# Software-pipelined vector work in the scores and aggregate stages, a split accumulator, and the matching output-stage changes

A Trainium2 kernel in raw Bass, reviewed for correctness before it was run.

## The reference

~~~python
import numpy as np
import jax
import jax.numpy as jnp
def _softmax(x, axis=-1):
    return jax.nn.softmax(x, axis=axis)
def _gelu(x):
    return jax.nn.gelu(x, approximate=True)
def _silu(x):
    return jax.nn.silu(x)
def _sigmoid(x):
    return jax.nn.sigmoid(x)
def _layernorm(x, axis=-1, eps=1e-05):
    m = jnp.mean(x, axis=axis, keepdims=True)
    v = jnp.var(x, axis=axis, keepdims=True)
    return (x - m) / jnp.sqrt(v + eps)
def _scatter_add(tgt, idx, src, axis=0):
    return tgt.at[idx].add(src)
def _segment_sum(src, seg, n):
    return jax.ops.segment_sum(src, seg, n)
kernel_name = 'mk_gnn_resnorm_d1_gnn_r8_62e729'
def setup_inputs(seed: int=0):
    np.random.seed(seed)
    _w = jnp.asarray
    def _rec_inputs():
        import jax
        import jax.numpy as jnp
        _gk = jax.random.key(seed)
        x = 7.22e-05 + 1 * jax.random.normal(jax.random.fold_in(_gk, 1), (6250, 256), jnp.float32)
        src = jax.random.randint(jax.random.fold_in(_gk, 2), (200000,), 0, 6250, jnp.int32)
        dst = jnp.minimum((6250 * jax.random.uniform(jax.random.fold_in(_gk, 3), (200000,)) ** 2.0).astype(jnp.int32), 49999)
        _o = jnp.argsort(dst, stable=True)
        src = src[_o]
        dst = dst[_o]
        edge_attr_5 = jax.random.uniform(jax.random.fold_in(_gk, 11), (200000, 5), jnp.float32, 0.0, 99.9996)
        node_type_19 = jax.random.randint(jax.random.fold_in(_gk, 13), (6250,), 0, 19, jnp.int32)
        return (x, src, dst, edge_attr_5, node_type_19)
    x, src, dst, edge_attr_5, node_type_19 = _rec_inputs()
    def _L0_gnn_setup():
        import jax, jax.numpy as jnp
        import numpy as np
        N = 4096
        E = 16384
        IN = 256
        OUT = 256
        TD = 32
        H = 4
        T = 19
        PROJ = OUT - 2 * TD
        DK = (OUT - TD) // H
        SQRT_DK = float(np.sqrt(DK))
        LN_EPS = 1e-05
        def time_emb(t, w, b):
            return jnp.cos(jnp.log(t + 1.0)[:, None] * w[None, :] + b[None, :])
        def typed_linear(x, W, b, node_type):
            out = jnp.zeros((x.shape[0], W.shape[2]), x.dtype)
            for t in range(W.shape[0]):
                out = jnp.where((node_type == t)[:, None], x @ W[t] + b[t], out)
            return out
        def seg_softmax(att, idx, n):
            m = jax.ops.segment_max(att, idx, num_segments=n)
            e = jnp.exp(att - m[idx])
            s = jax.ops.segment_sum(e, idx, num_segments=n)
            return e / (s[idx] + 1e-16)
        key = jax.random.key(seed)
        ks = jax.random.split(key, 8)
        x = jax.random.normal(ks[0], (N, IN), jnp.float32)
        node_type = jax.random.randint(ks[1], (N,), 0, T, jnp.int32)
        edge_index = jax.random.randint(ks[2], (2, E), 0, N, jnp.int32)
        times = jax.random.uniform(ks[3], (E, 3), jnp.float32, 0.0, 100.0)
        edge_attr = jnp.concatenate([times, node_type[edge_index[0]][:, None].astype(jnp.float32), node_type[edge_index[1]][:, None].astype(jnp.float32)], axis=1)
        s = 0.02
        Wk = jax.random.normal(ks[4], (T, IN, PROJ), jnp.float32) * s
        Wq = jax.random.normal(ks[5], (T, IN, PROJ), jnp.float32) * s
        Wv = jax.random.normal(ks[6], (T, IN, PROJ), jnp.float32) * s
        bk = jnp.zeros((T, PROJ), jnp.float32)
        bq = jnp.zeros((T, PROJ), jnp.float32)
        bv = jnp.zeros((T, PROJ), jnp.float32)
        Wa = jax.random.normal(ks[7], (T, 2 * OUT, IN), jnp.float32) * s
        ba = jnp.zeros((T, IN), jnp.float32)
        gamma = jnp.ones((T, IN), jnp.float32)
        beta = jnp.zeros((T, IN), jnp.float32)
        w_time = jnp.asarray(1.0 / 10 ** np.linspace(0, 1.5, TD), jnp.float32)
        b_time = jnp.zeros((TD,), jnp.float32)
        return dict(x=x, node_type=node_type, edge_index=edge_index, edge_attr=edge_attr, Wk=Wk, bk=bk, Wq=Wq, bq=bq, Wv=Wv, bv=bv, Wa=Wa, ba=ba, gamma=gamma, beta=beta, w_time=w_time, b_time=b_time)
    _L0_gnn_all = _L0_gnn_setup()
    _L0_gnn_in = {k: v for k, v in _L0_gnn_all.items() if k in ('Wk', 'bk', 'Wq', 'bq', 'Wv', 'bv', 'Wa', 'ba', 'gamma', 'beta', 'w_time', 'b_time')}
    del _L0_gnn_all
    return {'x': x, 'src': src, 'dst': dst, 'edge_attr_5': edge_attr_5, 'node_type_19': node_type_19, 'L0_gnn_Wk': _L0_gnn_in['Wk'], 'L0_gnn_bk': _L0_gnn_in['bk'], 'L0_gnn_Wq': _L0_gnn_in['Wq'], 'L0_gnn_bq': _L0_gnn_in['bq'], 'L0_gnn_Wv': _L0_gnn_in['Wv'], 'L0_gnn_bv': _L0_gnn_in['bv'], 'L0_gnn_Wa': _L0_gnn_in['Wa'], 'L0_gnn_ba': _L0_gnn_in['ba'], 'L0_gnn_gamma': _L0_gnn_in['gamma'], 'L0_gnn_beta': _L0_gnn_in['beta'], 'L0_gnn_w_time': _L0_gnn_in['w_time'], 'L0_gnn_b_time': _L0_gnn_in['b_time']}
def reference(x, src, dst, edge_attr_5, node_type_19, L0_gnn_Wk, L0_gnn_bk, L0_gnn_Wq, L0_gnn_bq, L0_gnn_Wv, L0_gnn_bv, L0_gnn_Wa, L0_gnn_ba, L0_gnn_gamma, L0_gnn_beta, L0_gnn_w_time, L0_gnn_b_time):
    import jax
    import jax.numpy as jnp
    def _L0_gnn_ref(x, node_type, edge_index, edge_attr, Wk, bk, Wq, bq, Wv, bv, Wa, ba, gamma, beta, w_time, b_time):
        import jax, jax.numpy as jnp
        import numpy as np
        N = 4096
        E = 16384
        IN = 256
        OUT = 256
        TD = 32
        H = 4
        T = 19
        PROJ = OUT - 2 * TD
        DK = (OUT - TD) // H
        SQRT_DK = float(np.sqrt(DK))
        LN_EPS = 1e-05
        def time_emb(t, w, b):
            return jnp.cos(jnp.log(t + 1.0)[:, None] * w[None, :] + b[None, :])
        def typed_linear(x, W, b, node_type):
            out = jnp.zeros((x.shape[0], W.shape[2]), x.dtype)
            for t in range(W.shape[0]):
                out = jnp.where((node_type == t)[:, None], x @ W[t] + b[t], out)
            return out
        def seg_softmax(att, idx, n):
            m = jax.ops.segment_max(att, idx, num_segments=n)
            e = jnp.exp(att - m[idx])
            s = jax.ops.segment_sum(e, idx, num_segments=n)
            return e / (s[idx] + 1e-16)
        row, col = (edge_index[0], edge_index[1])
        n = x.shape[0]
        K = typed_linear(x, Wk, bk, node_type)
        Q = typed_linear(x, Wq, bq, node_type)
        V = typed_linear(x, Wv, bv, node_type)
        e0 = time_emb(edge_attr[:, 0], w_time, b_time)
        e1 = time_emb(edge_attr[:, 1], w_time, b_time)
        e2 = time_emb(edge_attr[:, 2], w_time, b_time)
        def edge_msgs(Kn, Qn, Vn, ek, eq):
            k = jnp.concatenate([Kn, ek], axis=1).reshape(-1, H, DK)
            q = jnp.concatenate([Qn, eq], axis=1).reshape(-1, H, DK)
            att = jnp.einsum('ehd,ed->eh', k, q.sum(axis=1)) / SQRT_DK
            v = jnp.concatenate([Vn, ek], axis=1).reshape(-1, H, DK)
            return (att, v)
        att, v = edge_msgs(K[row], Q[col], V[row], e1, e2)
        att_i, v_i = edge_msgs(K[col], Q[row], V[col], e2, e1)
        att = seg_softmax(att, col, n)
        att_i = seg_softmax(att_i, row, n)
        res = (v * att[:, :, None]).reshape(-1, H * DK)
        res = jnp.concatenate([res, e0], axis=1)
        res_i = (v_i * att_i[:, :, None]).reshape(-1, H * DK)
        res_i = jnp.concatenate([res_i, e0], axis=1)
        agg = jax.ops.segment_sum(res, col, num_segments=n) + jax.ops.segment_sum(res_i, row, num_segments=n)
        h = jnp.concatenate([agg, agg], axis=1)
        o = typed_linear(h, Wa, ba, node_type)
        y = o + x
        mu = y.mean(axis=-1, keepdims=True)
        var = y.var(axis=-1, keepdims=True)
        yn = (y - mu) / jnp.sqrt(var + LN_EPS)
        return yn * gamma[node_type] + beta[node_type]
    edge_index = jnp.stack([src, dst])
    x = _layernorm(x + _L0_gnn_ref(x, node_type_19, edge_index, edge_attr_5, L0_gnn_Wk, L0_gnn_bk, L0_gnn_Wq, L0_gnn_bq, L0_gnn_Wv, L0_gnn_bv, L0_gnn_Wa, L0_gnn_ba, L0_gnn_gamma, L0_gnn_beta, L0_gnn_w_time, L0_gnn_b_time), axis=-1)
    return x
_drawn_inputs = setup_inputs
def setup_inputs(seed=0):
    import zlib
    import numpy as np
    out = dict(_drawn_inputs(seed))
    spreads = {'L0_gnn_bk': (0.0, 0.8),
     'L0_gnn_bq': (0.0, 0.8),
     'L0_gnn_bv': (0.0, 0.8),
     'L0_gnn_ba': (0.0, 0.8),
     'L0_gnn_gamma': (1.0, 0.2),
     'L0_gnn_beta': (0.0, 0.1),
     'L0_gnn_b_time': (0.0, 0.1)}
    factors = {'L0_gnn_Wk': 8.0, 'L0_gnn_Wq': 8.0, 'L0_gnn_Wv': 8.0}
    for name, (base, spread) in spreads.items():
        noise = np.random.default_rng([zlib.crc32(name.encode()), seed]).standard_normal(out[name].shape)
        drawn = base * np.exp(spread * noise) if base else spread * noise
        out[name] = jnp.asarray(drawn.astype(out[name].dtype))
    for name, factor in factors.items():
        out[name] = (out[name] * factor).astype(out[name].dtype)
    return out
~~~

## The kernel before

This version passed the check below.

Parts that the change does not touch are left out, as marked.

~~~python
import math
from contextlib import ExitStack
import numpy as np
import concourse.bass as bass
from concourse import mybir
F32 = mybir.dt.float32
BF16 = mybir.dt.bfloat16
I32 = mybir.dt.int32
ALU = mybir.AluOpType
ACT = mybir.ActivationFunctionType
AX = mybir.AxisListType.X
P = 128
MAGIC = 12582912.0
LOW = -1.0e38
PAD_LO = 128.0
LN_EPS = 1e-05
class Sizes:
    def __init__(self, x, dst, Wk, Wa, w_time):
        self.N, self.IN = x.shape
        self.E = dst.shape[0]
        self.T, _, self.PROJ = Wk.shape
        self.TD = w_time.shape[0]
# ... lines 23 to 53 left out
class Scope:
# ... lines 55 to 57 left out
    def sb(self, name, shape, dt=F32):
        return self.ctx.enter_context(self.nc.sbuf_tensor(f"{self.tag}_{name}", shape, dt))
    def pb(self, name, shape=(P, 512), dt=F32):
        return self.ctx.enter_context(self.nc.psum_tensor(f"{self.tag}_{name}", list(shape), dt))
    def sem(self, name):
        self.held.append(self.nc.alloc_semaphore(f"{self.tag}_{name}"))
# ... lines 64 to 89 left out
def project(nc, k, S, x, ntype, Wk, bk, Wq, bq, Wv, bv, table):
    H, DK, PROJ, T, KC = S.H, S.DK, S.PROJ, S.T, S.KC
    TAIL = PROJ - (H - 1) * DK
    WN = 2 * PROJ + DK
    with ExitStack() as ctx:
        s = Scope(nc, ctx, "proj")
        W = s.sb("W", [P, KC, T, WN])
        Wqr = s.sb("Wqr", [P, KC, T, PROJ])
        B = s.sb("B", [T, WN])
# ... lines 99 to 186 left out
        def _(act):
            def tile(o, rows, n):
                act.wait_ge(s_xT, n + 1)
                nc.scalar.activation(xT[:, :, 0:rows], pT[:, 0:KC * P].rearrange("p (c n) -> p c n", c=KC)[:, :, 0:rows], ACT.Copy).then_inc(s_xTc, 1)
                act.wait_ge(s_p, n + 1)
                act.wait_ge(s_kv, 16 * n)
                nc.scalar.activation(k.qs[0:rows, bass.ds(o * DK, DK)], pP[0:rows, 2 * PROJ:WN], ACT.Copy)
                nc.scalar.activation(kv[0:rows, :], pP[0:rows, 0:2 * PROJ], ACT.Copy).then_inc(s_pc, 1)
            act.wait_ge(s_wq, 1)
            if full:
# ... lines 197 to 204 left out
def sort_edges(nc, k, S, src, dst, edge_attr, recs):
    CT, CE, REST, SG, NO, NT, REC = S.CT, S.CE, S.REST, S.SG, S.NO, S.NT, S.REC
    NG = CT // SG
# ... lines 208 to 222 left out
def count_owners(nc, k, S, src, dst, edge_attr, recs, raw, own, piece, ea, inval, ramp_hi, oh_lo, oh_hi, tri, sel, base):
    CT, CE, REST, SG, NO, NT, REC = S.CT, S.CE, S.REST, S.SG, S.NO, S.NT, S.REC
    NG = CT // SG
    TC = -(-NT // 4)
    assert TC <= 512
    with ExitStack() as ctx:
# ... lines 229 to 265 left out
        @block.gpsimd
        def _(pool):
            link, _ = chain(pool, s_prep)
            link(nc.gpsimd.iota(ramp_ti[:], pattern=[[1, NT]], base=0, channel_multiplier=0))
# ... lines 270 to 281 left out
        def _(dve):
# ... lines 283 to 296 left out
            with dve.Fori(0, NG // 2) as i:
                for par in range(2):
                    dve.wait_ge(s_h, 2 * i + par)
                    one_hots(nc, S, k, oh_lo, oh_hi, piece, ramp_hi, par, (2 * i + par) * SG).then_inc(s_oh, 1)
            dve.wait_ge(s_h, NG + 1)
            nc.vector.tensor_copy(hs[:, 0, :], pH[0][:, 0:NO])
            link(nc.vector.tensor_copy(hs[:, 1, :], pH[1][:, 0:NO]))
            nc.vector.tensor_copy(junk[:], pH[1][:, 0:NO]).then_inc(s_hc, 1)
            for d in range(2):
# ... lines 306 to 316 left out
                nc.vector.tensor_scalar(ge[:], ramp_ti[:], stc[0:NO, d:d + 1], None, ALU.is_ge).then_inc(s_oc, 1)
                dve.wait_ge(s_ot, d + 1)
                for n in range(4):
                    w = min(TC, NT - n * TC)
# ... lines 321 to 323 left out
        def _(pe):
            pe.wait_ge(s_c, 4)
            nc.tensor.matmul(pH[0][:, 0:NO], zero[:], zero[:, 0:NO], start=True, stop=True)
            nc.tensor.matmul(pH[1][:, 0:NO], zero[:], zero[:, 0:NO], start=True, stop=True).then_inc(s_h, 1)
            with pe.Fori(0, NG // 2) as i:
                for par in range(2):
                    pe.wait_ge(s_oh, 2 * i + par + 1)
                    for d in range(2):
                        for t in range(SG):
# ... lines 333 to 336 left out
            for d in range(2):
                pe.wait_ge(s_hc, d + 1)
                nc.tensor.matmul(pO[0][:, 0:NO], triT[:], hs[:, d, :], start=True, stop=True)
                nc.tensor.matmul(pO[1][:, 0:NO], ones[:], hs[:, d, :], start=True, stop=True).then_inc(s_o, 1)
                pe.wait_ge(s_oc, d + 1)
                for n in range(4):
                    w = min(TC, NT - n * TC)
                    last = nc.tensor.matmul(pO[n][0:1, 0:w], ones[0:NO, 0:1], ge[:, n * TC:n * TC + w], start=True, stop=True)
                last.then_inc(s_ot, 1)
def place_edges(nc, k, S, recs, raw, own, piece, ea, inval, ramp_hi, oh_lo, oh_hi, tri, sel, base):
    CT, SG, NO, NT, REC = S.CT, S.SG, S.NO, S.NT, S.REC
    NG, Q = CT // SG, S.SG // 4
    with ExitStack() as ctx:
# ... lines 350 to 376 left out
        def _(act):
            act.wait_ge(s_addr, 1)
            for d in range(2):
                act.wait_ge(s_cnt[d], 1)
                nc.scalar.activation(cur[:, d, :], pC[d][:, 0:NO], ACT.Copy).then_inc(s_cur[d], 1)
            with act.Fori(0, NG // 2) as i:
                for par in range(2):
# ... lines 384 to 387 left out
                    nc.scalar.activation(own_g[:, par], own[:, :, bass.ds(g * SG, SG)], ACT.Copy)
                    nc.scalar.activation(piece_g[:, par, 0:4 * SG].rearrange("p (d a t) -> p d a t", d=2, a=2), piece[:, :, :, bass.ds(g * SG, SG)], ACT.Copy).then_inc(s_stage, 1)
                    for d in range(2):
                        e = ea[:, bass.ds(g * SG, SG), :]
# ... lines 392 to 398 left out
                    act.wait_ge(s_rowp, g + 1)
                    nc.scalar.activation(rows[:], pT[0:64, 0, :], ACT.Copy).then_inc(s_rows, 1)
                    for q in range(Q):
                        n = Q * g + q
                        act.wait_ge(s_tps, n + 1)
                        nc.scalar.activation(t_lo[:], pT[:], ACT.Copy).then_inc(s_tlo, 1)
                        for t in range(4):
                            for d in range(2):
                                act.wait_ge(s_cnt[d], 4 * n + t + 2)
                                nc.scalar.activation(cur[:, d, :], pC[d][:, 0:NO], ACT.Copy).then_inc(s_cur[d], 1)
        @block.tensor
        def _(pe):
            for d in range(2):
                nc.tensor.matmul(pC[d][:, 0:NO], k.ident[:], base[:, d, :], start=True, stop=True).then_inc(s_cnt[d], 1)
            with pe.Fori(0, NG // 2) as i:
                for par in range(2):
# ... lines 415 to 418 left out
                    pe.wait_ge(s_rows, g + 1)
                    pe.wait_ge(s_oh, g + 1)
                    for q in range(Q):
                        n = Q * g + q
# ... lines 423 to 434 left out
                        for t in range(4):
                            for d in range(2):
# ... lines 437 to 439 left out
                                nc.tensor.matmul(pC[d][:, 0:NO], oh_lo[:, par, d, :, 4 * q + t], oh_hi[:, par, d, :, 4 * q + t],
                                                 start=False, stop=True, skip_group_check=True).then_inc(s_cnt[d], 1)
                        last.then_inc(s_l, 1)
        @block.vector
        def _(dve):
            nc.vector.memset(piece_g[:], 0.0).then_inc(s_addr, 1)
            nc.vector.memset(slot[:], 0.0).then_inc(s_selr, 1)
            PER = 2 * 5
            with dve.Fori(0, NG // 2) as i:
                link, n_link = chain(dve, s_link, i * PER)
                for par in range(2):
                    g = 2 * i + par
                    dve.wait_ge(s_l, Q * g)
                    one_hots(nc, S, k, oh_lo, oh_hi, piece, ramp_hi, par, g * SG).then_inc(s_oh, 1)
                    dve.wait_ge(s_stage, 2 * g + 1)
                    for q in range(Q):
# ... lines 456 to 465 left out
                        nc.vector.tensor_tensor(prod[:, q % 2].rearrange("p (t d) o -> p t d o", d=2),
                                                pL[q % 2][:, 0:8 * NO].rearrange("p (t d o) -> p t d o", t=4, d=2),
                                                oh_hi[:, par, :, :, 4 * q:4 * q + 4].rearrange("p d o t -> p t d o"),
                                                ALU.mult).then_inc(s_selr, 1)
                        dve.wait_ge(s_selr, n + 2)
                        last = nc.vector.tensor_reduce(found[:, par, :, 4 * q:4 * q + 4].rearrange("p d t -> p t d"),
# ... lines 472 to 481 left out
        @block.gpsimd
        def _(pool):
            with pool.Fori(0, NG // 2) as i:
                for par in range(2):
                    pool.wait_ge(s_stage, 4 * i + 2 * par + 2)
                    pool.wait_ge(s_addr, 2 * i + par + 2)
                    pool.sem_inc(s_turn, 1)
                    for d in range(2):
# ... lines 490 to 493 left out
            for par in range(2):
                pool.wait_ge(s_scat[par], (NG // 2) * 32 * SG)
def gather(nc, k, S, d, rec_d, table, spill, keys, att_d, w_time, b_time):
    NT, G, DK, PROJ, TD, H, REC, VW, ROW, NB = S.NT, S.G, S.DK, S.PROJ, S.TD, S.H, S.REC, S.VW, S.ROW, S.NB
    F3 = 3 * TD
    HF = G // 2 * F3
    QC = DK - TD
    with ExitStack() as ctx:
# ... lines 502 to 516 left out
        with ExitStack() as ctx2:
# ... lines 518 to 531 left out
            def _(act):
                for n, bs in enumerate(loads):
                    act.wait_ge(s_t, n + 1)
                    if n >= 2:
                        act.wait_ge(s_o, 16 * (n - 1))
                    nc.scalar.activation(attT[:, n % 2, 0:len(bs), :], pA[n % 2][:, 0:len(bs), :], ACT.Copy).then_inc(s_c, 1)
            @block.sync
            def _(sp):
# ... lines 540 to 546 left out
def prepare(nc, k, S, s, d, rec_d, keys, w_time, b_time, rec, lo_i, blk, wb, bq, key, keyT, att, pT):
    NT, G, TD, REC, NB = S.NT, S.G, S.TD, S.REC, S.NB
    F3 = 3 * TD
    NK = NB * 32 // P + (NB * 32 % P > 0)
# ... lines 551 to 553 left out
    def _(sp):
        sp.dma_start(rec[:], rec_d.rearrange("(p c) f -> p c f", p=P)).then_inc(s_r, 16)
        sp.dma_start(wb[:, 0:TD], w_time.unsqueeze(0)).then_inc(s_w, 16)
        sp.dma_start(wb[:, TD:2 * TD], b_time.unsqueeze(0)).then_inc(s_w, 16)
        sp.wait_ge(s_blk, 1)
        for t in range(G):
            for word, col in ((0, 1), (1, 0), (2, 2)):
                sp.dma_start(blk[t * REC + word:t * REC + word + 1, t * F3 + col * TD:t * F3 + (col + 1) * TD], wb[:, 0:TD]).then_inc(s_w, 16)
            sp.dma_start(blk[t * REC + 3:t * REC + 4, t * F3:(t + 1) * F3], bq[:]).then_inc(s_w, 16)
        for n in range(NK):
            w = min(P, NB * 32 - n * P)
            sp.wait_ge(s_c, n + 1)
            sp.dma_start(keys[n * P:n * P + w, :], keyT[0:w, n, :]).then_inc(s_ko, 16)
        sp.wait_ge(s_ko, 16 * NK)
        sp.wait_ge(s_w, 32 + 64 * G)
    @block.vector
    def _(dve):
        link, _ = chain(dve, s_dve)
        link(nc.vector.memset(blk[:], 0.0))
        dve.wait_ge(s_w, 32)
        link(nc.vector.tensor_scalar(wb[:, 0:2 * TD], wb[:, 0:2 * TD], 1.0 / (2 * math.pi), None, ALU.mult))
        nc.vector.tensor_scalar(bq[:].rearrange("p (a b) -> p a b", a=3), bc(wb[:, TD:2 * TD], 1, 3), 0.25, None, ALU.add).then_inc(s_blk, 1)
        link(nc.vector.memset(key[:], -1.0))
        nc.vector.memset(att[:], 0.0)
        dve.wait_ge(s_r, 16)
        link(nc.vector.tensor_copy(key[:, 0:NT], rec[:, :, 3]))
        nc.vector.tensor_scalar(rec[:, :, 3], rec[:, :, 3], 0.0, 1.0, ALU.mult, ALU.add).then_inc(s_key, 1)
        link(nc.vector.tensor_copy(lo_i[:], key[:, 0:NT]))
        link(nc.vector.tensor_scalar(lo_i[:], lo_i[:], P - 1, None, ALU.bitwise_and))
# ... lines 583 to 585 left out
    def _(pe):
        pe.wait_ge(s_key, 1)
        for n in range(NK):
            w = min(P, NB * 32 - n * P)
            if n:
                pe.wait_ge(s_c, n)
            nc.tensor.transpose(pT[0:w, 0, :], key[:, n * P:n * P + w], k.ident[:]).then_inc(s_t, 1)
    @block.scalar
    def _(act):
# ... lines 595 to 597 left out
        for n in range(NK):
            w = min(P, NB * 32 - n * P)
            act.wait_ge(s_t, n + 1)
            nc.scalar.activation(keyT[0:w, n, :], pT[0:w, 0, :], ACT.Copy).then_inc(s_c, 1)
def scores(nc, k, S, s, d, table, spill, rec, blk, att):
    NT, G, DK, PROJ, TD, H, REC, VW, ROW = S.NT, S.G, S.DK, S.PROJ, S.TD, S.H, S.REC, S.VW, S.ROW
    F3 = 3 * TD
    HG = G // 2
    QC = DK - TD
    NI = NT // (2 * G)
# ... lines 608 to 631 left out
    @block.gpsimd
    def _(pool):
        with pool.Fori(0, NI) as i:
            for h in range(2):
                pool.wait_ge(s_idx, 2 * i + h + 1)
                pool.wait_ge(s_att, 2 * i + h)
                pool.wait_ge(s_v[h], 32 * i)
                pool.sem_inc(s_turn, 1)
                for t in range(G):
                    nc.gpsimd.indirect_dma_start(row[h][:, t, 0:2 * PROJ], None, table,
                                                 bass.IndirectOffsetOnAxis(idx[h][:, t:t + 1], 0)).then_inc(s_g[h], 16)
    @block.sync
    def _(sp):
        with sp.Fori(0, NI) as i:
            for h in range(2):
                t0 = i * 2 * G + h * G
                sp.wait_ge(s_g[h], 16 * G * (i + 1))
                sp.dma_start(spill[:, bass.ds(t0, G), 0:PROJ], row[h][:, :, 0:PROJ]).then_inc(s_v[h], 16)
                sp.wait_ge(s_sin, 2 * i + h + 1)
                sp.dma_start(spill[:, bass.ds(t0, G), PROJ:VW], row[h][:, :, 2 * PROJ:ROW]).then_inc(s_v[h], 16)
        for h in range(2):
            sp.wait_ge(s_v[h], 32 * NI)
    @block.scalar
    def _(act):
        act.wait_ge(s_att, 2)
        with act.Fori(0, NI) as i:
            for h in range(2):
                n = 2 * i + h
                t0 = n * G
                act.wait_ge(s_g[h], 16 * G * i)
                nc.scalar.activation(idx[h][:], word4[:, bass.ds(t0, G), 4], ACT.Copy).then_inc(s_idx, 1)
                act.wait_ge(s_lt, n)
                nc.scalar.activation(logs[h][:, 0:G * REC], rec[:, bass.ds(t0, G), :].rearrange("p t f -> p (t f)"), ACT.Copy).then_inc(s_lg, 1)
                act.wait_ge(s_lt, n + 1)
                nc.scalar.activation(logT[h][:], pX[0:G * REC, 0:P], ACT.Copy).then_inc(s_ltc, 1)
                for u in range(2):
                    act.wait_ge(s_u[u], n + 1)
                    act.wait_ge(s_fr[u], n)
                    nc.scalar.activation(turns[:, u], pU[u][:], ACT.Copy, bias=MAGIC).then_inc(s_tu[u], 1)
                act.wait_ge(s_ot, n + 1)
                act.wait_ge(s_q, n)
                nc.scalar.activation(ohT[h][:], pO[:], ACT.Copy).then_inc(s_otc, 1)
                act.wait_ge(s_fr[1], n + 1)
                act.wait_ge(s_v[h], 32 * i)
                act.wait_ge(s_att, n)
                nc.scalar.activation(row[h][:, :, 2 * PROJ:ROW], frac[h][:, :, 0:2 * TD], ACT.Sin, scale=-2 * math.pi)
                nc.scalar.activation(eq[h][:], frac[h][:, :, 2 * TD:F3], ACT.Sin, scale=-2 * math.pi).then_inc(s_sin, 1)
    @block.tensor
    def _(pe):
        with pe.Fori(0, NI) as i:
            for h in range(2):
# ... lines 683 to 688 left out
                pe.wait_ge(s_ltc, n)
                nc.tensor.transpose(pX[:, 0:P], logs[h][:], k.ident[:]).then_inc(s_lt, 1)
                pe.wait_ge(s_ltc, n + 1)
                for u in range(2):
                    pe.wait_ge(s_fr[u], n)
                    nc.tensor.matmul(pU[u][:].rearrange("p t f -> p (t f)"), logT[h][:], blk[:, u * HG * F3:(u + 1) * HG * F3],
                                     start=True, stop=True).then_inc(s_u[u], 1)
                pe.wait_ge(s_oh, n + 1)
                pe.wait_ge(s_otc, n)
                for t in range(G):
                    last = nc.tensor.transpose(pO[:, t, :], oh[h][:, :, t], k.ident_b[:])
                last.then_inc(s_ot, 1)
                pe.wait_ge(s_otc, n + 1)
                pe.wait_ge(s_att, n)
                for t in range(G):
                    last = nc.tensor.matmul(pQ[h][:, t, :], ohT[h][:, t, :], k.qs[:, bass.ds(tiles[t] * DK, DK)], start=True, stop=True)
                last.then_inc(s_q, 1)
    @block.vector
    def _(dve):
        nc.vector.memset(logs[0][:], 0.0).then_inc(s_att, 1)
        nc.vector.memset(logs[1][:], 0.0).then_inc(s_att, 1)
        PER = 4
        with dve.Fori(0, NI) as i:
            link, n_link = chain(dve, s_link, i * PER)
            for h in range(2):
                n = 2 * i + h
                t0 = n * G
                dve.wait_ge(s_ot, n)
                nc.vector.tensor_tensor(oh[h][:], bc(k.lo[d][:, bass.ds(t0, G)], 1, P), k.ramp16[:, :, 0:G], ALU.is_equal).then_inc(s_oh, 1)
                dve.wait_ge(s_sin, n)
                for u in range(2):
                    dve.wait_ge(s_tu[u], n + 1)
                    nc.vector.scalar_tensor_tensor(out=frac[h][:, u * HG:(u + 1) * HG, :], in0=turns[:, u], scalar=MAGIC, in1=pU[u][:],
                                                   op0=ALU.subtract, op1=ALU.subtract).then_inc(s_fr[u], 1)
                dve.wait_ge(s_q, n + 1)
                dve.wait_ge(s_sin, n + 1)
                link(nc.vector.tensor_tensor(pQ[h][:, :, QC:DK], pQ[h][:, :, QC:DK], eq[h][:], ALU.add))
                dve.wait_ge(s_g[h], 16 * G * (i + 1))
                link(nc.vector.tensor_tensor(prod[:], row[h][:, :, PROJ:PROJ + H * DK].rearrange("p t (h f) -> p t h f", h=H),
                                             bc(pQ[h][:], 2, H), ALU.mult))
                nc.vector.tensor_reduce(att[:, bass.ds(t0, G), :], prod[:], op=ALU.add, axis=AX).then_inc(s_att, 1)
            assert n_link[0] == PER, n_link
def softmax(nc, k, S, d, att_d, keys, alpha_d):
    TP, SPn, H, NT2 = S.TP, S.SP, S.H, S.NT2
    C = TP * P
    SCALE = 1.0 / math.sqrt(S.DK)
    with ExitStack() as ctx:
        s = Scope(nc, ctx, f"soft{d}")
        a = s.sb("a", [SPn, H, C])
        m = s.sb("m", [SPn, H, C])
        v = s.sb("v", [SPn, H, C])
        key = s.sb("key", [SPn, C + 2])
        run = s.sb("run", [SPn, C + 1])
        low = s.sb("low", [SPn, C])
        stop = s.sb("stop", [SPn, C])
        ends = s.sb("ends", [SPn, 3 + 1, H])
        keep = s.sb("keep", [H, 3, P])
# ... lines 746 to 754 left out
        NIN = 1 + 2 * (SPn > 1)
# ... lines 756 to 779 left out
        def _(pe):
            for f in range(3):
                pe.wait_ge(s_c, f + 1)
                nc.tensor.transpose(pE[0:H, f * P:f * P + SPn], ends[:, f, :], k.ident[0:SPn, 0:SPn]).then_inc(s_t, 1)
            for n in range(4):
                pe.wait_ge(s_c, 4 + n)
                nc.tensor.transpose(pE[0:H, 0:SPn], ends[:, 3, :], k.ident[0:SPn, 0:SPn]).then_inc(s_t, 1)
                pe.wait_ge(s_e, n + 1)
                src = carry[:, 0:SPn] if n % 2 == 0 else carry[:, 2:SPn + 2]
                nc.tensor.transpose(pF[0:SPn, 0:H], src, k.ident[0:H, 0:H]).then_inc(s_f, 1)
        @block.scalar
        def _(act):
# ... lines 792 to 795 left out
        def _(dve):
# ... lines 797 to 833 left out
            for h in range(H):
                nc.vector.tensor_tensor(a[:, h, :], a[:, h, :], v[:, h, :], ALU.subtract).then_inc(s_sub, 1)
            dve.wait_ge(s_exp, H)
            scans(2, False, run[:, 0:C], a, m, 1, 0.0, ALU.mult, ALU.add)
            last_of_run(3)
            for h in range(H):
                link(nc.vector.tensor_scalar(v[:, h, :], v[:, h, :], 1e-16, None, ALU.add))
                link(nc.vector.reciprocal(v[:, h, :], v[:, h, :]))
                nc.vector.tensor_tensor(a[:, h, :], a[:, h, :], v[:, h, :], ALU.mult).then_inc(s_o, 1)
def aggregate(nc, k, S, d, spill, alpha_d):
    NT, G, DK, PROJ, TD, H, VW, NB, NT2, OUT = S.NT, S.G, S.DK, S.PROJ, S.TD, S.H, S.VW, S.NB, S.NT2, S.OUT
    NI = NT // (2 * G)
    with ExitStack() as ctx:
        s = Scope(nc, ctx, f"agg{d}")
        al = s.sb("al", [P, NT2, H])
        with ExitStack() as ctx2:
# ... lines 850 to 868 left out
            def _(act):
                for n, bs in enumerate(loads):
                    act.wait_ge(s_t, n + 1)
                    nc.scalar.activation(al[:, bs[0] * 32:(bs[-1] + 1) * 32, :].rearrange("p t h -> p (t h)"),
                                         pA[n % 2][:, 0:len(bs), :].rearrange("p b e -> p (b e)"), ACT.Copy).then_inc(s_c, 1)
            @block.vector
            def _(dve):
                if d == 0:
                    nc.vector.memset(k.acc[:], 0.0)
        with ExitStack() as ctx2:
            s2 = Scope(nc, ctx2, f"sum{d}")
            row = [s2.sb(f"row{n}", [P, G, VW]) for n in range(2)]
            oh = [s2.sb(f"oh{n}", [P, G, P]) for n in range(2)]
            mark = s2.sb("mark", [P, 1])
            pS = [s2.pb(f"pS{n}", [P, 2, VW]) for n in range(4)]
            s_v = [s2.sem(f"v{n}") for n in range(2)]
            s_w, s_p, s_add = s2.sem("w"), s2.sem("p"), s2.sem("add")
            block = ctx2.enter_context(nc.Block())
            @block.sync
            def _(sp):
                with sp.Fori(0, NI) as i:
                    for h in range(2):
                        sp.wait_ge(s_p, (2 * i + h) * (G // 2))
                        sp.dma_start(row[h][:], spill[:, bass.ds((2 * i + h) * G, G), :]).then_inc(s_v[h], 16)
            @block.tensor
            def _(pe):
                nc.tensor.matmul(pS[0][:, 0, :], k.ident[:], k.acc[:, 0:VW], start=True, stop=True).then_inc(s_p, G // 2)
                with pe.Fori(0, NI) as i:
                    for h in range(2):
                        n = 2 * i + h
                        pe.wait_ge(s_w, n + 1)
                        for t in range(G):
                            if t % 2 == 0:
                                pe.wait_ge(s_add, n * G + t + 2)
                            last = nc.tensor.matmul(pS[t // 2 % 4][:, t % 2, :], oh[h][:, t, :], row[h][:, t, :], start=True, stop=True)
                            if t % 2:
                                last.then_inc(s_p, 1)
            @block.vector
            def _(dve):
                nc.vector.memset(mark[:], 0.0).then_inc(s_add, G)
                with dve.Fori(0, NI) as i:
                    for h in range(2):
                        n = 2 * i + h
                        t0 = n * G
                        _, tiles = nc.values_load_multi_w_load_instructions(
                            k.otile[d][0:1, bass.ds(t0, G)], engines=[nc.vector.engine], min_val=0, max_val=S.NO - 1,
                            skip_runtime_bounds_check_because="an owner's tile")
                        dve.wait_ge(s_p, n * (G // 2))
                        nc.vector.tensor_tensor(oh[h][:], bc(k.lo[d][:, bass.ds(t0, G)], 2, P), bc(k.ramp[:], 1, G), ALU.is_equal)
                        dve.wait_ge(s_v[h], 16 * (i + 1))
                        r = row[h][:, :, 0:H * DK].rearrange("p t (h f) -> p t h f", h=H)
                        nc.vector.tensor_tensor(r, r, bc(al[:, bass.ds(t0, G), :], 3, DK), ALU.mult).then_inc(s_w, 1)
                        for t in range(G):
                            if t % 2 == 0:
                                dve.wait_ge(s_p, (n + 1) * (G // 2) + t // 2 + 1)
                            dve.wait_ge(s_add, (n + 1) * G + t)
                            o = k.acc[:, bass.ds(tiles[t] * VW, VW)]
                            nc.vector.tensor_tensor(o, o, pS[t // 2 % 4][:, t % 2, :], ALU.add).then_inc(s_add, 1)
def output(nc, k, S, x, ntype, Wa, ba, gamma, beta, out):
    T, OUT, IN, KC = S.T, S.OUT, S.IN, S.KC
    OC = OUT // P
    full = S.NO - 1
    with ExitStack() as ctx:
        s = Scope(nc, ctx, "out")
        W = s.sb("W", [P, OC, T, IN])
        W2 = s.sb("W2", [P, T, IN])
        B = s.sb("B", [T, 3, IN])
        tid_i = s.sb("tid_i", [T, 1], I32)
        tid = s.sb("tid", [T, 1])
        xr = s.sb("xr", [P, IN])
        ty = s.sb("ty", [P, P], I32)
        aT = s.sb("aT", [P, OC, P])
        am = s.sb("am", [P, T, OC, P])
        oneT = s.sb("oneT", [T, P])
        y = s.sb("y", [P, IN])
        z = s.sb("z", [P, IN])
        sq = s.sb("sq", [P, IN])
        st = s.sb("st", [P, 8])
        pT, pP, pG = s.pb("pT"), s.pb("pP"), s.pb("pG")
        s_w, s_w2, s_id, s_wr, s_x, s_aT, s_aTc, s_m, s_p, s_y, s_o, s_link, s_q, s_sq = [
            s.sem(n) for n in ("w", "w2", "id", "wr", "x", "aT", "aTc", "m", "p", "y", "o", "link", "q", "sq")]
        block = ctx.enter_context(nc.Block())
        @block.sync
        def _(sp):
            for c in range(OC):
                sp.dma_start(W[:, c], Wa[:, c * P:(c + 1) * P, :].rearrange("t p n -> p t n")).then_inc(s_w, 16)
            for j, b in enumerate((ba, gamma, beta)):
                sp.dma_start(B[:, j, :], b).then_inc(s_w, 16)
            for c in range(OC):
                sp.wait_ge(s_wr, c)
                sp.dma_start(W2[:], Wa[:, OUT + c * P:OUT + (c + 1) * P, :].rearrange("t p n -> p t n")).then_inc(s_w2, 16)
            def tile(rows, o):
                sp.wait_ge(s_y, o)
                sp.dma_start(xr[0:rows, :], x[bass.ds(o * P, rows), :]).then_inc(s_x, 16)
                sp.dma_start(ty[:, 0:rows], bc(ntype[bass.ds(o * P, rows)], 0, P)).then_inc(s_x, 16)
                sp.wait_ge(s_y, o + 1)
                sp.dma_start(out[bass.ds(o * P, rows), :], z[0:rows, :]).then_inc(s_o, 16)
            if full:
                with sp.Fori(0, full) as o:
                    tile(P, o)
            tile(S.LAST, full)
            sp.wait_ge(s_o, 16 * S.NO)
        @block.gpsimd
        def _(pool):
            nc.gpsimd.iota(tid_i[:], pattern=[[0, 1]], base=0, channel_multiplier=1).then_inc(s_id, 1)
        @block.tensor
        def _(pe):
            def tile(rows, o):
                pe.wait_ge(s_aTc, o)
                pe.wait_ge(s_y, o)
                for c in range(OC):
                    last = nc.tensor.transpose(pT[:, c * P:(c + 1) * P], k.cur_acc[:, c * P:(c + 1) * P], k.ident[:])
                last.then_inc(s_aT, 1)
                for t in range(T):
                    pe.wait_ge(s_m, o * T + t + 1)
                    for c in range(OC):
                        nc.tensor.matmul(pP[0:rows, 0:IN], am[:, t, c, 0:rows], W[:, c, t, :], start=(t == 0 and c == 0), stop=False)
                nc.tensor.matmul(pP[0:rows, 0:IN], oneT[:, 0:rows], B[:, 0, :], start=False, stop=True)
                nc.tensor.matmul(pG[0:rows, 0:2 * IN], oneT[:, 0:rows], B[:, 1:3, :].rearrange("t a n -> t (a n)"),
                                 start=True, stop=True).then_inc(s_p, 1)
            def staged(rows, o):
                pe.wait_ge(s_q, o + 1)
                tile(rows, o)
            pe.wait_ge(s_wr, OC)
            if full:
                with pe.Fori(0, full) as o:
                    staged(P, o)
            staged(S.LAST, full)
        @block.scalar
        def _(act):
            def tile(rows, o):
                act.wait_ge(s_aT, o)
                nc.scalar.activation(k.cur_acc[:], k.acc[:, bass.ds(o * OUT, OUT)], ACT.Copy).then_inc(s_q, 1)
                act.wait_ge(s_aT, o + 1)
                act.wait_ge(s_m, o * T)
                nc.scalar.activation(aT[:], pT[:, 0:OC * P].rearrange("p (c n) -> p c n", c=OC), ACT.Copy).then_inc(s_aTc, 1)
                for r in range(2):
                    act.wait_ge(s_sq, 4 * o + 2 * r + 1)
                    nc.scalar.activation(st[0:rows, 5:6], st[0:rows, 4:5], ACT.Sqrt).then_inc(s_sq, 1)
            if full:
                with act.Fori(0, full) as o:
                    tile(P, o)
            tile(S.LAST, full)
        @block.vector
        def _(dve):
            link, _ = chain(dve, s_link)
            dve.wait_ge(s_w, 16 * (OC + 3))
            dve.wait_ge(s_id, 1)
            link(nc.vector.tensor_copy(tid[:], tid_i[:]))
            for c in range(OC):
                dve.wait_ge(s_w2, 16 * (c + 1))
                nc.vector.tensor_tensor(W[:, c], W[:, c], W2[:], ALU.add).then_inc(s_wr, 1)
            PER = 19
            def tile(rows, o):
                link, n_link = chain(dve, s_link, 1 + o * PER)
                dve.wait_ge(s_x, 32 * (o + 1))
                link(nc.vector.tensor_scalar(oneT[:, 0:rows], ty[0:T, 0:rows], tid[:, 0:1], None, ALU.is_equal))
                dve.wait_ge(s_aTc, o + 1)
                for t in range(T):
                    nc.vector.scalar_tensor_tensor(out=am[:, t, :, 0:rows], in0=bc(ty[:, 0:rows], 1, OC), scalar=float(t),
                                                   in1=aT[:, :, 0:rows], op0=ALU.is_equal, op1=ALU.mult).then_inc(s_m, 1)
                dve.wait_ge(s_p, o + 1)
                R = slice(0, rows)
                link(nc.vector.tensor_tensor(y[R, :], xr[R, :], pP[R, 0:IN], ALU.add))
                def normalise(dst_, r):
                    link(nc.vector.tensor_reduce(st[R, 0:1], y[R, :], op=ALU.add, axis=AX))
                    link(nc.vector.tensor_scalar(st[R, 1:2], st[R, 0:1], 1.0 / IN, None, ALU.mult))
                    link(nc.vector.tensor_scalar(y[R, :], y[R, :], st[R, 1:2], None, ALU.subtract))
                    link(nc.vector.tensor_tensor(sq[R, :], y[R, :], y[R, :], ALU.mult))
                    link(nc.vector.tensor_reduce(st[R, 3:4], sq[R, :], op=ALU.add, axis=AX))
                    nc.vector.tensor_scalar(st[R, 4:5], st[R, 3:4], 1.0 / IN, LN_EPS, ALU.mult, ALU.add).then_inc(s_sq, 1)
                    dve.wait_ge(s_sq, 4 * o + 2 * r + 2)
                    link(nc.vector.reciprocal(st[R, 6:7], st[R, 5:6]))
# ... lines 1042 to 1056 left out
def gnn_resnorm(nc, x, src, dst, edge_attr_5, node_type_19, Wk, bk, Wq, bq, Wv, bv, Wa, ba, gamma, beta, w_time, b_time, out):
    Scope.held = []
    S = Sizes(x, dst, Wk, Wa, w_time)
    recs = [nc.dram_tensor(f"recs{d}", [P * S.NT, S.REC], F32, kind="Internal").ap() for d in range(2)]
    table = nc.dram_tensor("table", [S.N, 2 * S.PROJ], F32, kind="Internal").ap()
    spill = [nc.dram_tensor(f"spill{d}", [P, S.NT, S.VW], F32, kind="Internal").ap() for d in range(2)]
    keys = [nc.dram_tensor(f"keys{d}", [S.NT2, P], F32, kind="Internal").ap() for d in range(2)]
    att = [nc.dram_tensor(f"att{d}", [S.NT2, S.H, P], F32, kind="Internal").ap() for d in range(2)]
    alpha = [nc.dram_tensor(f"alpha{d}", [S.NT2, S.H, P], F32, kind="Internal").ap() for d in range(2)]
    with ExitStack() as ctx:
# ... lines 1067 to 1069 left out
        k.ident_b = s.sb("ident_b", [P, P], BF16)
        k.ramp_i = s.sb("ramp_i", [P, P], I32)
        k.ramp = s.sb("ramp", [P, P])
        k.ramp16 = s.sb("ramp16", [P, P, S.SG], BF16)
        k.qs = s.sb("qs", [P, S.NO * S.DK])
        k.otile = [s.sb(f"otile{d}", [1, S.NT], I32) for d in range(2)]
        k.lo = [s.sb(f"lo{d}", [P, S.NT], BF16) for d in range(2)]
        constants(nc, k, S)
        project(nc, k, S, x, node_type_19, Wk, bk, Wq, bq, Wv, bv, table)
        sort_edges(nc, k, S, src, dst, edge_attr_5, recs)
        Scope.retire(nc)
        for d in range(2):
            gather(nc, k, S, d, recs[d], table, spill[d], keys[d], att[d], w_time, b_time)
            softmax(nc, k, S, d, att[d], keys[d], alpha[d])
            Scope.retire(nc)
        k.acc = s.sb("acc", [P, S.NO * S.OUT])
        k.cur_acc = s.sb("cur_acc", [P, S.OUT])
        for d in range(2):
            aggregate(nc, k, S, d, spill[d], alpha[d])
            Scope.retire(nc)
        output(nc, k, S, x, node_type_19, Wa, ba, gamma, beta, out)
        Scope.retire(nc)
_INS = ["x", "src", "dst", "edge_attr_5", "node_type_19", "L0_gnn_Wk", "L0_gnn_bk", "L0_gnn_Wq", "L0_gnn_bq", "L0_gnn_Wv",
        "L0_gnn_bv", "L0_gnn_Wa", "L0_gnn_ba", "L0_gnn_gamma", "L0_gnn_beta", "L0_gnn_w_time", "L0_gnn_b_time"]
def kernel(**inputs):
    import concourse.bacc as bacc
    from concourse.bass_utils import run_bass_kernel_spmd
    nc = bacc.Bacc("TRN2", target_bir_lowering=False, num_devices=1)
    arrays, args = {}, []
    for name in _INS:
        a = np.ascontiguousarray(inputs[name])
        arrays[f"in_{name}"] = a
        args.append(nc.dram_tensor(f"in_{name}", a.shape, mybir.dt.from_np(a.dtype), kind="ExternalInput").ap())
    out = nc.dram_tensor("out_x", inputs["x"].shape, F32, kind="ExternalOutput").ap()
# ... lines 1104 to 1107 left out
~~~

## The change

The vector engine now prepares the one-hots and fractional phases of turn n+1 before it scores turn n, so that TensorE and ScalarE have work while scoring runs. The aggregate stage does the same with weighing and adding. It also keeps two accumulator halves by tile parity, so that consecutive adds need not wait for each other. GpSimd sums the halves tile by tile in the output stage, and the staging buffer for the second half of `Wa` moves onto `am` to make room.

~~~diff
--- before.py
+++ after.py
@@ -706,29 +706,35 @@
     @block.vector
     def _(dve):
         nc.vector.memset(logs[0][:], 0.0).then_inc(s_att, 1)
         nc.vector.memset(logs[1][:], 0.0).then_inc(s_att, 1)
-        PER = 4
-        with dve.Fori(0, NI) as i:
-            link, n_link = chain(dve, s_link, i * PER)
-            for h in range(2):
-                n = 2 * i + h
-                t0 = n * G
-                dve.wait_ge(s_ot, n)
-                nc.vector.tensor_tensor(oh[h][:], bc(k.lo[d][:, bass.ds(t0, G)], 1, P), k.ramp16[:, :, 0:G], ALU.is_equal).then_inc(s_oh, 1)
-                dve.wait_ge(s_sin, n)
-                for u in range(2):
-                    dve.wait_ge(s_tu[u], n + 1)
-                    nc.vector.scalar_tensor_tensor(out=frac[h][:, u * HG:(u + 1) * HG, :], in0=turns[:, u], scalar=MAGIC, in1=pU[u][:],
-                                                   op0=ALU.subtract, op1=ALU.subtract).then_inc(s_fr[u], 1)
-                dve.wait_ge(s_q, n + 1)
-                dve.wait_ge(s_sin, n + 1)
-                link(nc.vector.tensor_tensor(pQ[h][:, :, QC:DK], pQ[h][:, :, QC:DK], eq[h][:], ALU.add))
-                dve.wait_ge(s_g[h], 16 * G * (i + 1))
-                link(nc.vector.tensor_tensor(prod[:], row[h][:, :, PROJ:PROJ + H * DK].rearrange("p t (h f) -> p t h f", h=H),
-                                             bc(pQ[h][:], 2, H), ALU.mult))
-                nc.vector.tensor_reduce(att[:, bass.ds(t0, G), :], prod[:], op=ALU.add, axis=AX).then_inc(s_att, 1)
-            assert n_link[0] == PER, n_link
+        def features(n, h):
+            dve.wait_ge(s_ot, n)
+            nc.vector.tensor_tensor(oh[h][:], bc(k.lo[d][:, bass.ds(n * G, G)], 1, P), k.ramp16[:, :, 0:G], ALU.is_equal).then_inc(s_oh, 1)
+            dve.wait_ge(s_sin, n)
+            for u in range(2):
+                dve.wait_ge(s_tu[u], n + 1)
+                nc.vector.scalar_tensor_tensor(out=frac[h][:, u * HG:(u + 1) * HG, :], in0=turns[:, u], scalar=MAGIC, in1=pU[u][:],
+                                               op0=ALU.subtract, op1=ALU.subtract).then_inc(s_fr[u], 1)
+        def score(n, h, turn):
+            link, _ = chain(dve, s_link, n * 2)
+            dve.wait_ge(s_q, n + 1)
+            dve.wait_ge(s_sin, n + 1)
+            link(nc.vector.tensor_tensor(pQ[h][:, :, QC:DK], pQ[h][:, :, QC:DK], eq[h][:], ALU.add))
+            dve.wait_ge(s_g[h], 16 * G * (turn + 1))
+            link(nc.vector.tensor_tensor(prod[:], row[h][:, :, PROJ:PROJ + H * DK].rearrange("p t (h f) -> p t h f", h=H),
+                                         bc(pQ[h][:], 2, H), ALU.mult))
+            nc.vector.tensor_reduce(att[:, bass.ds(n * G, G), :], prod[:], op=ALU.add, axis=AX).then_inc(s_att, 1)
+        features(0, 0)
+        if NI > 1:
+            with dve.Fori(0, NI - 1) as i:
+                features(2 * i + 1, 1)
+                score(2 * i, 0, i)
+                features(2 * i + 2, 0)
+                score(2 * i + 1, 1, i)
+        features(2 * NI - 1, 1)
+        score(2 * NI - 2, 0, NI - 1)
+        score(2 * NI - 1, 1, NI - 1)
 def softmax(nc, k, S, d, att_d, keys, alpha_d):
     TP, SPn, H, NT2 = S.TP, S.SP, S.H, S.NT2
     C = TP * P
     SCALE = 1.0 / math.sqrt(S.DK)
@@ -891,9 +897,9 @@
                         sp.wait_ge(s_p, (2 * i + h) * (G // 2))
                         sp.dma_start(row[h][:], spill[:, bass.ds((2 * i + h) * G, G), :]).then_inc(s_v[h], 16)
             @block.tensor
             def _(pe):
-                nc.tensor.matmul(pS[0][:, 0, :], k.ident[:], k.acc[:, 0:VW], start=True, stop=True).then_inc(s_p, G // 2)
+                nc.tensor.matmul(pS[0][:, 0, :], k.ident[:], k.acc[:, 0, 0:VW], start=True, stop=True).then_inc(s_p, G // 2)
                 with pe.Fori(0, NI) as i:
                     for h in range(2):
                         n = 2 * i + h
                         pe.wait_ge(s_w, n + 1)
@@ -905,41 +911,49 @@
                                 last.then_inc(s_p, 1)
             @block.vector
             def _(dve):
                 nc.vector.memset(mark[:], 0.0).then_inc(s_add, G)
-                with dve.Fori(0, NI) as i:
-                    for h in range(2):
-                        n = 2 * i + h
-                        t0 = n * G
-                        _, tiles = nc.values_load_multi_w_load_instructions(
-                            k.otile[d][0:1, bass.ds(t0, G)], engines=[nc.vector.engine], min_val=0, max_val=S.NO - 1,
-                            skip_runtime_bounds_check_because="an owner's tile")
-                        dve.wait_ge(s_p, n * (G // 2))
-                        nc.vector.tensor_tensor(oh[h][:], bc(k.lo[d][:, bass.ds(t0, G)], 2, P), bc(k.ramp[:], 1, G), ALU.is_equal)
-                        dve.wait_ge(s_v[h], 16 * (i + 1))
-                        r = row[h][:, :, 0:H * DK].rearrange("p t (h f) -> p t h f", h=H)
-                        nc.vector.tensor_tensor(r, r, bc(al[:, bass.ds(t0, G), :], 3, DK), ALU.mult).then_inc(s_w, 1)
-                        for t in range(G):
-                            if t % 2 == 0:
-                                dve.wait_ge(s_p, (n + 1) * (G // 2) + t // 2 + 1)
-                            dve.wait_ge(s_add, (n + 1) * G + t)
-                            o = k.acc[:, bass.ds(tiles[t] * VW, VW)]
-                            nc.vector.tensor_tensor(o, o, pS[t // 2 % 4][:, t % 2, :], ALU.add).then_inc(s_add, 1)
+                def weigh(n, h, turn):
+                    dve.wait_ge(s_p, n * (G // 2))
+                    nc.vector.tensor_tensor(oh[h][:], bc(k.lo[d][:, bass.ds(n * G, G)], 2, P), bc(k.ramp[:], 1, G), ALU.is_equal)
+                    dve.wait_ge(s_v[h], 16 * (turn + 1))
+                    r = row[h][:, :, 0:H * DK].rearrange("p t (h f) -> p t h f", h=H)
+                    nc.vector.tensor_tensor(r, r, bc(al[:, bass.ds(n * G, G), :], 3, DK), ALU.mult).then_inc(s_w, 1)
+                def add(n):
+                    _, tiles = nc.values_load_multi_w_load_instructions(
+                        k.otile[d][0:1, bass.ds(n * G, G)], engines=[nc.vector.engine], min_val=0, max_val=S.NO - 1,
+                        skip_runtime_bounds_check_because="an owner's tile")
+                    for t in range(G):
+                        if t % 2 == 0:
+                            dve.wait_ge(s_p, (n + 1) * (G // 2) + t // 2 + 1)
+                        dve.wait_ge(s_add, (n + 1) * G + t - 1)
+                        o = k.acc[:, t % 2, bass.ds(tiles[t] * VW, VW)]
+                        nc.vector.tensor_tensor(o, o, pS[t // 2 % 4][:, t % 2, :], ALU.add).then_inc(s_add, 1)
+                weigh(0, 0, 0)
+                if NI > 1:
+                    with dve.Fori(0, NI - 1) as i:
+                        weigh(2 * i + 1, 1, i)
+                        add(2 * i)
+                        weigh(2 * i + 2, 0, i + 1)
+                        add(2 * i + 1)
+                weigh(2 * NI - 1, 1, NI - 1)
+                add(2 * NI - 2)
+                add(2 * NI - 1)
 def output(nc, k, S, x, ntype, Wa, ba, gamma, beta, out):
     T, OUT, IN, KC = S.T, S.OUT, S.IN, S.KC
     OC = OUT // P
     full = S.NO - 1
     with ExitStack() as ctx:
         s = Scope(nc, ctx, "out")
         W = s.sb("W", [P, OC, T, IN])
-        W2 = s.sb("W2", [P, T, IN])
         B = s.sb("B", [T, 3, IN])
         tid_i = s.sb("tid_i", [T, 1], I32)
         tid = s.sb("tid", [T, 1])
         xr = s.sb("xr", [P, IN])
         ty = s.sb("ty", [P, P], I32)
         aT = s.sb("aT", [P, OC, P])
         am = s.sb("am", [P, T, OC, P])
+        W2 = am[:].rearrange("p t c n -> p t (c n)")[:, :, 0:IN]
         oneT = s.sb("oneT", [T, P])
         y = s.sb("y", [P, IN])
         z = s.sb("z", [P, IN])
         sq = s.sb("sq", [P, IN])
@@ -955,9 +969,9 @@
             for j, b in enumerate((ba, gamma, beta)):
                 sp.dma_start(B[:, j, :], b).then_inc(s_w, 16)
             for c in range(OC):
                 sp.wait_ge(s_wr, c)
-                sp.dma_start(W2[:], Wa[:, OUT + c * P:OUT + (c + 1) * P, :].rearrange("t p n -> p t n")).then_inc(s_w2, 16)
+                sp.dma_start(W2, Wa[:, OUT + c * P:OUT + (c + 1) * P, :].rearrange("t p n -> p t n")).then_inc(s_w2, 16)
             def tile(rows, o):
                 sp.wait_ge(s_y, o)
                 sp.dma_start(xr[0:rows, :], x[bass.ds(o * P, rows), :]).then_inc(s_x, 16)
                 sp.dma_start(ty[:, 0:rows], bc(ntype[bass.ds(o * P, rows)], 0, P)).then_inc(s_x, 16)
@@ -970,8 +984,12 @@
             sp.wait_ge(s_o, 16 * S.NO)
         @block.gpsimd
         def _(pool):
             nc.gpsimd.iota(tid_i[:], pattern=[[0, 1]], base=0, channel_multiplier=1).then_inc(s_id, 1)
+            with pool.Fori(0, S.NO) as o:
+                pool.wait_ge(s_aT, o)
+                nc.gpsimd.tensor_tensor(k.cur_acc[:], k.acc[:, 0, bass.ds(o * OUT, OUT)], k.acc[:, 1, bass.ds(o * OUT, OUT)],
+                                        ALU.add).then_inc(s_q, 1)
         @block.tensor
         def _(pe):
             def tile(rows, o):
                 pe.wait_ge(s_aTc, o)
@@ -996,10 +1014,8 @@
             staged(S.LAST, full)
         @block.scalar
         def _(act):
             def tile(rows, o):
-                act.wait_ge(s_aT, o)
-                nc.scalar.activation(k.cur_acc[:], k.acc[:, bass.ds(o * OUT, OUT)], ACT.Copy).then_inc(s_q, 1)
                 act.wait_ge(s_aT, o + 1)
                 act.wait_ge(s_m, o * T)
                 nc.scalar.activation(aT[:], pT[:, 0:OC * P].rearrange("p (c n) -> p c n", c=OC), ACT.Copy).then_inc(s_aTc, 1)
                 for r in range(2):
@@ -1016,9 +1032,9 @@
             dve.wait_ge(s_id, 1)
             link(nc.vector.tensor_copy(tid[:], tid_i[:]))
             for c in range(OC):
                 dve.wait_ge(s_w2, 16 * (c + 1))
-                nc.vector.tensor_tensor(W[:, c], W[:, c], W2[:], ALU.add).then_inc(s_wr, 1)
+                nc.vector.tensor_tensor(W[:, c], W[:, c], W2, ALU.add).then_inc(s_wr, 1)
             PER = 19
             def tile(rows, o):
                 link, n_link = chain(dve, s_link, 1 + o * PER)
                 dve.wait_ge(s_x, 32 * (o + 1))
@@ -1081,9 +1097,9 @@
         for d in range(2):
             gather(nc, k, S, d, recs[d], table, spill[d], keys[d], att[d], w_time, b_time)
             softmax(nc, k, S, d, att[d], keys[d], alpha[d])
             Scope.retire(nc)
-        k.acc = s.sb("acc", [P, S.NO * S.OUT])
+        k.acc = s.sb("acc", [P, 2, S.NO * S.OUT])
         k.cur_acc = s.sb("cur_acc", [P, S.OUT])
         for d in range(2):
             aggregate(nc, k, S, d, spill[d], alpha[d])
             Scope.retire(nc)
~~~

## The check

The check is the build for the chip, then a run in the instruction-level simulator with its race detector on. The run must end, and the outputs must be finite and agree with the reference within bounds. The ways it can end:

A. it passes
B. a data race: two accesses to the same memory (SBUF, PSUM or DRAM) that nothing orders, a PSUM bank conflict among them
C. a semaphore race: a wait that different increments can meet, or an increment or clear that is not ordered with a wait and can change what the wait sees
D. deadlock or hang: instructions wait on each other for ever, whether the build finds the cycle, the simulator stops, or the run times out
E. NaN or inf turns up in an output or on the way
F. wrong values: finite, but they differ from the reference by more than the check allows
G. a read of memory that was never written or still holds another tile's data, or an access out of bounds
H. the build refuses the kernel: no space, an operand or instruction that the hardware rules do not allow, or a check of the builder such as low-precision accumulation
I. the chip stops the program with an error

## The review, before the run

**Scores: new DVE order.** The order is now features(n-1), score(n-2), features(n), score(n-1). Before, it was features(n-1), score(n-1), features(n). Any buffer whose reuse depended on "features(n-1) comes after score(n-2)" has to be checked again.

- `eq[h]` and the Sin columns of `row[h]`: ACT waits `s_fr[1], n + 1`. That is features(n), which still follows score(n-2), whose add and mult are both waited on through `link`. Safe.
- `pQ[h]`: PE waits `s_oh, n + 1`, so features(n) has started after score(n-2)'s linked reads. Safe.
- `oh`, `frac`, `turns`, `pU`: the waits on `s_ot`, `s_sin`, `s_tu` and `s_fr` are unchanged and sufficient.
- `prod`: used only by DVE, in order, with a linked add before the next mult. Safe.
- `s_link`: score(n) starts at base `n * 2` with two links per score. The count agrees.
- Deadlock: features(n+1) needs PE, ACT and SP work that depends on scores no later than n-1. No cycle.

**Gather into `row[h]` (least trusted).** Pool writes `row[h][:, t, 0:2 * PROJ]`, columns 0 to 383. Score(n-2) reads `row[h][:, :, PROJ:PROJ + H * DK]`, columns 192 to 415 of the same buffer. Before gather(n), Pool waits on three semaphores.

- `pool.wait_ge(s_att, 2 * i + h)`: the two `logs` memsets already put 2 into `s_att`. The value n therefore proves only n-2 scores, numbers 0 to n-3. Covering score(n-2) would take n+1.
- `pool.wait_ge(s_v[h], 32 * i)`: the spill of turn n-2 is finished. The spill depends on `s_g` and `s_sin`, not on scoring.
- `pool.wait_ge(s_idx, 2 * i + h + 1)`: ACT wrote idx(n) at the top of its trip. Its previous trip waited `s_fr[1]` ≥ n, which is features(n-1).

In the old order features(n-1) followed score(n-2), and that was the real protection. It now precedes score(n-2).

With n = 2, `s_att` ≥ 2 is met by the memsets alone. `s_idx` ≥ 3 needs features(1), which DVE issues before score(0). `s_v[0]` ≥ 32 needs only the spill. Gather 2 may therefore write `row[0]` while score(0)'s mult reads it. ACT's `s_g[h]` wait proves only that gather 0 landed, which is also what score(0) waits for. The PE chain reaches ACT through `s_ot` and `s_q` and carries no later DVE work. No path orders the two. In practice the spill may outlast the mult and leave the values right, but a happens-before check should still report the pair.

**Aggregate.**
- `wait_ge(s_add, (n + 1) * G + t - 1)`, with a start value of G, proves every add up to two back. Add t-1 goes to the other half because G is even. Safe.
- PE's reuse of `pS` waits for `n * G + t + 2`, which covers both adds of the bank. Safe.
- `weigh(n)` waits `s_p` ≥ nG/2, so PE has finished turn n-2 on `oh[h]`. The `turn` arguments match the `s_v` counts, tail included.
- weigh(n) ahead of add(n-1) forms no cycle, since PE turn n-1 needs only weigh(n-1) and the adds of turn n-2.
- The memset of `k.acc[:]` covers both halves.

**Output.**
- `W2` on `am`: both are 19·256 fp32 words. The first `am` write waits `s_aTc`, which follows PE's `s_wr, OC`. Safe.
- `cur_acc`: Pool waits `s_aT` ≥ o and PE waits `s_q` ≥ o+1, with 49 increments for 49 tiles. Safe.
- Space: the two halves take 98 KiB. With the visible constants and output buffers the total is near 200 KiB, under the roughly 208 KiB that the Trainium skill's SBUF page gives as usable. Tight, but it appears to fit.
- Numerics: only the order of summation changes.

Chances: A 9%, B 81%, C 3%, D 2%, E 0.5%, F 1.5%, G 1%, H 2%, I 0%.

Forecast: B

## The result

The version failed with a data race.

~~~text
RaceCondition: Single-core race (core 0)
WRITE(score0_row0) without proper synchronization with prior op READ(score0_row0) which is DVE instruction #6347, but this WRITE is only synchronized with DVE instructions through #6345. The current op is SDMA packets on SWDGE queue 0 (qPoolDynamic) engines 0,1,2,3,4,5,6,7,8,9,10,11,12,13,14,15 (#3152 on engine 0).
Prior Instruction I-2783 : DVE TensorTensor wait:S[score0_g0]>=R[DVE_tmp_2780] out=[dt.float32@score0_prod_set:[[1792, 128], [1, 1792]]] in=[dt.float32@score0_row0_set+192:[[3584, 128], [448, 8], [1, 224]], dt.float32@score0_pQ0_set:[[448, 128], [56, 8], [0, 4], [1, 56]]] op=AluOpType.mult  update:S[score0_link]++1
Current Instruction I-2331 :  PL DMACopy out=[dt.float32@score0_row0_set:[[3584, 128], [1, 384]]] in=[dt.float32@table_set:[[384, 6250], [1, 384]], dt.int32@score0_idx0_set:[[8, 128], [1, 1]], R[Pool_last_index_2329]] queue=qPoolDynamic mode=Copy oob_is_err=True cce_op=AluOpType.bypass single_packet=False ant_dge_precooked=False  update:S[score0_g0]+=16
~~~

## The repair

A later version passed the same check. Against the failing version:

~~~diff
--- before.py
+++ after.py
@@ -628,19 +628,19 @@
     s_idx = s.sem("idx")
     s_turn = s.sem("turn")
     block = s.ctx.enter_context(nc.Block())
     word4 = rec[:].bitcast(I32)
     @block.gpsimd
     def _(pool):
         with pool.Fori(0, NI) as i:
             for h in range(2):
                 pool.wait_ge(s_idx, 2 * i + h + 1)
-                pool.wait_ge(s_att, 2 * i + h)
+                pool.wait_ge(s_att, 2 * i + h + 1)
                 pool.wait_ge(s_v[h], 32 * i)
                 pool.sem_inc(s_turn, 1)
                 for t in range(G):
                     nc.gpsimd.indirect_dma_start(row[h][:, t, 0:2 * PROJ], None, table,
                                                  bass.IndirectOffsetOnAxis(idx[h][:, t:t + 1], 0)).then_inc(s_g[h], 16)
     @block.sync
     def _(sp):
         with sp.Fori(0, NI) as i:
             for h in range(2):
@@ -667,19 +667,19 @@
                 for u in range(2):
                     act.wait_ge(s_u[u], n + 1)
                     act.wait_ge(s_fr[u], n)
                     nc.scalar.activation(turns[:, u], pU[u][:], ACT.Copy, bias=MAGIC).then_inc(s_tu[u], 1)
                 act.wait_ge(s_ot, n + 1)
                 act.wait_ge(s_q, n)
                 nc.scalar.activation(ohT[h][:], pO[:], ACT.Copy).then_inc(s_otc, 1)
                 act.wait_ge(s_fr[1], n + 1)
                 act.wait_ge(s_v[h], 32 * i)
-                act.wait_ge(s_att, n)
+                act.wait_ge(s_att, n + 1)
                 nc.scalar.activation(row[h][:, :, 2 * PROJ:ROW], frac[h][:, :, 0:2 * TD], ACT.Sin, scale=-2 * math.pi)
                 nc.scalar.activation(eq[h][:], frac[h][:, :, 2 * TD:F3], ACT.Sin, scale=-2 * math.pi).then_inc(s_sin, 1)
     @block.tensor
     def _(pe):
         with pe.Fori(0, NI) as i:
             for h in range(2):
                 n = 2 * i + h
                 t0 = n * G
                 _, tiles = nc.values_load_multi_w_load_instructions(
@@ -693,19 +693,19 @@
                     pe.wait_ge(s_fr[u], n)
                     nc.tensor.matmul(pU[u][:].rearrange("p t f -> p (t f)"), logT[h][:], blk[:, u * HG * F3:(u + 1) * HG * F3],
                                      start=True, stop=True).then_inc(s_u[u], 1)
                 pe.wait_ge(s_oh, n + 1)
                 pe.wait_ge(s_otc, n)
                 for t in range(G):
                     last = nc.tensor.transpose(pO[:, t, :], oh[h][:, :, t], k.ident_b[:])
                 last.then_inc(s_ot, 1)
                 pe.wait_ge(s_otc, n + 1)
-                pe.wait_ge(s_att, n)
+                pe.wait_ge(s_att, n + 1)
                 for t in range(G):
                     last = nc.tensor.matmul(pQ[h][:, t, :], ohT[h][:, t, :], k.qs[:, bass.ds(tiles[t] * DK, DK)], start=True, stop=True)
                 last.then_inc(s_q, 1)
     @block.vector
     def _(dve):
         nc.vector.memset(logs[0][:], 0.0).then_inc(s_att, 1)
         nc.vector.memset(logs[1][:], 0.0).then_inc(s_att, 1)
         def features(n, h):
             dve.wait_ge(s_ot, n)
~~~

## Which parts matter

Each of these was run through the same check:

- only the part of the repair at lines 637 to 637 (from `pool.wait_ge(s_att, 2 * i + h)`) of the failing version: passed the check
- only the part of the repair at lines 676 to 676 (from `act.wait_ge(s_att, n)`) of the failing version: failed with a data race, as before
- only the part of the repair at lines 702 to 702 (from `pe.wait_ge(s_att, n)`) of the failing version: failed with a data race, as before

## Why

**The fault.** The failing line is in Pool's loop, which the change left untouched: `pool.wait_ge(s_att, 2 * i + h)`. It guards the gather of turn n = 2i + h into `row[h]`, the buffer that turn n-2 used. Two memsets of `logs` have already put 2 into `s_att`, so a value of n proves only n-2 finished scores, numbers 0 to n-3. Score n-2, which reads that buffer, is not among them.

Pool's other waits do not fill the gap.

- `pool.wait_ge(s_v[h], 32 * i)` proves that the spill of turn n-2 ended. The spill waits on `s_g` and `s_sin`, not on scoring.
- `pool.wait_ge(s_idx, 2 * i + h + 1)` proves that ACT has written the indices of turn n. ACT's trip before that waited for `s_fr[1]` to reach n, which is the fractional step of turn n-1.

In the version before, DVE ran that step of turn n-1 after the whole of score n-2. The `s_idx` path therefore ordered the gather behind the score by accident. The change makes the loop `features(2 * i + 1, 1)` and then `score(2 * i, 0, i)`, so the step of turn n-1 now comes before score n-2. With n = 2, the memsets alone meet `s_att` ≥ 2, and of DVE's work `s_idx` ≥ 3 needs nothing later than features(1).

The tool reports this pair. The read is the mult on `score0_row0_set+192`, 8 rows of 224 words, which are columns 192 to 415. The write is a gather of 384 words at the start of the row, so columns 192 to 383 are shared. The mult waits on a register value, which fits the copy inside `Fori` with `turn = i`; the copies after the loop compare with constants.

**The repair.** `pool.wait_ge(s_att, 2 * i + h + 1)` proves n-1 scores, numbers 0 to n-2. The increment sits on the `tensor_reduce`, which follows the linked mult, so the mult has finished its read. This holds for every n, so it cures the race and does not merely silence the report. Alone, it passed the check.

The other two lines are not needed for the cure, since the Pool line alone passed, and neither suffices, since each alone failed with a data race. The Sin writes already wait for `s_fr[1]` ≥ n + 1, and the `pQ` matmuls for `s_oh` ≥ n + 1. Both are signals from features(n), which still follows score n-2.

ACT's new wait cannot stand in for Pool's. ACT writes the indices of turn n before it reaches that wait in trip n, and the wait in trip n-1 covers only scores up to n-3. PE's new wait likewise comes after its transposes of the same turn, and at turn n-1 it also covers only scores up to n-3.

The Pool-only version passed the whole check, so the aggregate and output parts of the change are sound as far as this check sees. The evidence does not settle whether the unordered version would have produced wrong values in the simulator.

## On a chip

Harm is possible: the code has no ordering between the gather and the mult, so rows of a later turn could replace columns 192 to 383 while the earlier turn is still being scored, giving wrong scores without an error. The Trainium skill's DMA page says the DMA engines do not wait on semaphores themselves, so the buffer has to be protected by waits on the issuing sequencer, here Pool's. Whether the timing on a chip would make the two overlap is not shown.

## The review in hindsight

The forecast was B, and both the cause and the buffer were right. The deciding step was to count the memsets into the wait: "The value n therefore proves only n-2 scores, numbers 0 to n-3", and then to see that the old protection was the order of features(n-1) and score(n-2): "It now precedes score(n-2)."

It also predicted the needed value: "Covering score(n-2) would take n+1". That is the Pool line of the repair, and that line alone passed. Its clearance of the Sin columns and `eq[h]` through `s_fr[1], n + 1`, and of `pQ[h]` through `s_oh, n + 1`, is confirmed by the same run, since the other two lines of the repair were not needed.

The remark that the spill may outlast the mult was offered as a possibility, and no run shown measures it. No real flaw decided anything here.

## What to carry to other kernels

When a change reorders the work of one engine, recheck the waits on every other engine, including those in lines the change leaves alone, because a buffer may have been protected only by the old order. For each such wait, subtract the increments made before the loop and write down which turn the remaining count really proves. Check that the writer waits on a completion signal from each reader of the buffer, here the spill and the score, or on a later signal that still proves that reader complete in the new order.
